# A change to a kernel

A Trainium2 kernel in Tile for eight cores. Each change is traced through the code before it is run; then its result is given, and at the end why.

## The inputs

From the reference program:

~~~python
kernel_name = 'mk_vit_tower_postln_d1_tok_img768_r4_138674'
~~~

The reference program's inputs, by name, type and shape, before any split over the cores:

~~~text
x: bfloat16 [8, 3, 512, 192]
L0_tok_freq_bands: bfloat16 [6]
L0_tok_W: bfloat16 [192, 6912]
L0_attn_w_qkv: bfloat16 [576, 192]
L0_attn_b_qkv: bfloat16 [576]
L0_attn_w_proj: bfloat16 [192, 192]
L0_attn_b_proj: bfloat16 [192]
L0_ffn_gate_w: bfloat16 [8, 192]
L0_ffn_w13: bfloat16 [8, 1024, 192]
L0_ffn_w2: bfloat16 [8, 192, 512]
L0_ffn_norm_w: bfloat16 [8, 192]
~~~

## The kernel

This version passes the check below. Parts that the changes do not touch are left out, as marked.

~~~python
from contextlib import nullcontext
import numpy as np
import concourse.bass as bass
from concourse import mybir
from concourse.kernels.custom_comms.mesh import tile_mesh_allgather_device
dt = mybir.dt
A = mybir.AluOpType
AF = mybir.ActivationFunctionType
AX = mybir.AxisListType
ET = mybir.EngineType
BF, F16, F32, I32 = dt.bfloat16, dt.float16, dt.float32, dt.int32
R8 = ("core_a", "core_b", "hbm")
ALL = [list(range(8))]
CAP = 1280.0
SLOTS = 64
SINSCALE = 6.2831845 / 65536.0
def input_shard_spec():
    return {
        "x": (R8, None, None, None),
        "L0_tok_W": (R8, None),
        "L0_ffn_w13": (R8, None, None),
        "L0_ffn_w2": (R8, None, None),
        "L0_ffn_norm_w": (R8, None),
    }
def kernel(tc, ins, outs):
    nc = tc.nc
    V, S, G, T, Y = nc.vector, nc.scalar, nc.gpsimd, nc.tensor, nc.sync
    out = outs[0]
    with tc.sbuf_pool(name="cst", bufs=1) as cst, tc.sbuf_pool(name="wk", bufs=2) as wk, \
            tc.psum_pool(name="big", bufs=2) as pbig, tc.psum_pool(name="sm", bufs=4) as psm:
        def C(shape, d, name):
            return cst.tile(shape, d, name=name)
        def W(shape, d, name, bufs=2):
            return wk.tile(shape, d, name=name, bufs=bufs)
        def SM(shape, d):
            return psm.tile(shape, d, name="sm")
        def BIG(shape=(128, 2, 512), d=F32):
            return pbig.tile(list(shape), d, name="big")
# ... lines 39 to 45 left out
        S.dma_start(out=w_r[:], in_=ins["L0_tok_W"][:, 6144:6912])
        Y.dma_start(out=x_s[:, 0:2, :], in_=xv[:, 0:2, :])
        S.dma_start(out=fqb[:], in_=ins["L0_tok_freq_bands"][:].partition_broadcast(128))
# ... lines 49 to 55 left out
        G.affine_select(out=idf[:], in_=idf[:], compare_op=A.not_equal, fill=1.0, base=0, pattern=[[-1, 128]], channel_multiplier=1)
# ... lines 57 to 82 left out
        PCS = [[0], [1, 2], [3, 4, 5]]
        mine = [C([128, 216 * len(p)], BF, f"wmine{k}") for k, p in enumerate(PCS)]
        ev = [C([128, 8, 216 * len(p)], BF, f"WT{k}") for k, p in enumerate(PCS)]
        WT = [e[:].rearrange("p r (j o) -> p r j o", o=24) for e in ev]
        WI = {i: (k, q) for k, p in enumerate(PCS) for q, i in enumerate(p)}
        dum = C([1, 1], F32, "dum")
# ... lines 89 to 107 left out
        def w_piece(pc):
            ps = SM([128, 9 * len(PCS[pc]), 24], BF)
            for q, i in enumerate(PCS[pc]):
                for s in range(2):
                    T.transpose(ps[:, 9 * q + 4 * s:9 * q + 4 * s + 4, :].rearrange("p j o -> p (j o)"), wv[:, 6 * s + i, :], idb[0:96, 0:96])
            for q, i in enumerate(PCS[pc]):
                for s in range(2):
                    T.transpose(ps[64 * s:64 * s + 64, 9 * q + 8, :], wr[:, 6 * s + i, :], idb[0:24, 0:24])
            if pc == 2:
                return lambda: V.tensor_copy(mine[pc][:], ps[:].rearrange("p j o -> p (j o)"))
            S.copy(mine[pc][:], ps[:].rearrange("p j o -> p (j o)"))
        def phase(hf, i, pool):
            hs = slice(256 * hf, 256 * hf + 256)
            ph = W([128, 9, 256], I32, "ph", 3)
            V.tensor_scalar(ph[:, 0:4, :], xT[:, 0:4, hs], fq[:, i:i + 1], None, A.mult)
            if not pool:
                V.tensor_scalar(ph[:, 4:8, :], xT[:, 0:4, hs], fq[:, i:i + 1], 16384.0, A.mult, A.add)
                V.tensor_scalar(ph[:, 8, :], xT[:, 4, hs], fq[:, i:i + 1], off[:, 0:1], A.mult, A.add)
            else:
                V.tensor_scalar(ph[:, 4:6, :], xT[:, 0:2, hs], fq[:, i:i + 1], 16384.0, A.mult, A.add)
                G.tensor_scalar(ph[:, 6:8, :], xT[:, 2:4, hs], fq[:, i:i + 1], 16384.0, A.mult, A.add)
                G.tensor_scalar(ph[:, 8, :], xT[:, 4, hs], fq[:, i:i + 1], off[:, 0:1], A.mult, A.add)
            return ph
        sins = []
        def sin(c, ph):
            ft = W([128, 9, 256], F16, "ft", 4)
            lo = ph[:].rearrange("p a b -> p (a b)").bitcast(dt.int16).rearrange("p (a b t) -> p a b t", t=2, b=256)[:, :, :, 0]
            if c == 0:
                parts = [(slice(0, 4), slice(0, 256)), (slice(4, 9), slice(0, 256))]
            elif c == 11:
                parts = [(slice(0, 9), slice(0, 128)), (slice(0, 9), slice(128, 256))]
            else:
                parts = [(slice(0, 9), slice(0, 256))]
            for a, b in parts:
                sins.append(S.activation(ft[:, a, b], lo[:, a, b], AF.Sin, scale=SINSCALE).ins)
            return ft
        def tok_mm(acc, i, ft, tts=(0, 1)):
            for tt in tts:
                for j in range(9):
                    T.matmul(acc[:, tt, :], lhsT=ft[:, j, 128 * tt:128 * tt + 128], rhs=WT[WI[i][0]][:, :, 9 * WI[i][1] + j, :],
                             start=(i == 0 and j == 0 and tt == 0), stop=(i == 5 and j == 8), skip_group_check=True)
        h16s = {}
        def h_evac(hf, acc, tts=(0, 1)):
            if hf not in h16s:
                h16s[hf] = W([128, 2, 192], F16, "h16")
            h16 = h16s[hf]
            for tt in tts:
                V.tensor_copy(h16[:, tt, :], acc[:, tt, :])
            return h16
        def h_tr(hf, h16):
            hs = slice(256 * hf, 256 * hf + 256)
            ph = SM([128, 2, 256], F16)
            for tt in range(2):
                T.transpose(ph[:, 0, 128 * tt:128 * tt + 128], h16[:, tt, 0:128], idh[:])
            for tt in range(2):
                T.transpose(ph[0:64, 1, 128 * tt:128 * tt + 128], h16[:, tt, 128:192], idh[:])
            return lambda: (V.tensor_copy(hTa[:, hs], ph[:, 0, :]), V.tensor_copy(hTb[0:64, hs], ph[0:64, 1, :]))
        def qk_mm(ps, w, qd, hs):
            hsl = slice(12 * w + 4 * qd, 12 * w + 4 * qd + 4)
            T.matmul(ps, lhsT=qwa[:, hsl, :].rearrange("p a b -> p (a b)"), rhs=hTa[:, hs], start=True, stop=False)
            T.matmul(ps, lhsT=qwb[:, hsl, :].rearrange("p a b -> p (a b)"), rhs=hTb[:, hs], start=False, stop=True)
        def qkv_qk(hf, w, q0, q1):
            hs = slice(256 * hf, 256 * hf + 256)
            ps = SM([128, q1 - q0, 256], F32)
            for qd in range(q0, q1):
                qk_mm(ps[:, qd - q0, :], w, qd, hs)
            def evac():
                if w:
                    V.tensor_copy(qkT[:, 2, q0:q1, hs], ps[:])
                else:
                    for k in range(2):
                        V.tensor_scalar(qkT[:, k, q0:q1, hs], ps[:], em[:, k:k + 1], None, A.mult)
            return evac
        def qkv_v(hf, acc):
            for tt in range(2):
                t = 2 * hf + tt
                ts = slice(128 * t, 128 * t + 128)
                ps = SM([128, 12, 17], F32)
                T.matmul(ps[:], lhsT=hTa[:, ts], rhs=qwa[:, 24:36, 0:17], start=True, stop=False)
                T.matmul(ps[:], lhsT=hTb[:, ts], rhs=qwb[:, 24:36, 0:17], start=False, stop=True)
                V.tensor_copy(Vt[:, t, :, 0:17], ps[:])
            V.tensor_copy(h32[:, 2 * hf:2 * hf + 2, :], acc[:])
        def prep_attn():
            pa = SM([128, 36, 16], BF)
            pb = SM([64, 36, 16], BF)
            for j in range(6):
                T.transpose(pa[:, 6 * j:6 * j + 6, :].rearrange("p a b -> p (a b)"), wq_s[:, j, 0:128], idb[0:96, 0:96])
                T.transpose(pb[:, 6 * j:6 * j + 6, :].rearrange("p a b -> p (a b)"), wq_s[:, j, 128:192], idb[0:96, 0:96])
            return lambda: (V.tensor_copy(qwa[:, :, 0:16], pa[:]), V.tensor_copy(qwb[0:64, :, 0:16], pb[:]))
        def prep_proj():
            pa = SM([128, 192], BF)
            pb = SM([64, 192], BF)
            for j in range(2):
                T.transpose(pa[:, 96 * j:96 * j + 96], wp_s[:, j, 0:128], idb[0:96, 0:96])
                T.transpose(pb[:, 96 * j:96 * j + 96], wp_s[:, j, 128:192], idb[0:96, 0:96])
            return lambda: (V.tensor_copy(wpa[:], pa[:]), V.tensor_copy(wpb[0:64, :], pb[:]))
        exps = []
        main = [True]
        groups = [(a, kp, hp) for a in range(2) for kp in range(2) for hp in range(6)]
        Sq, Pq, O = [], [], []
        def attn_s(a, kp, hp):
            qs = slice(256 * a, 256 * a + 256)
            Sx = BIG([128, 2, 2, 256])
            qd, k = hp // 2, hp % 2
            for kk in range(2):
                kt = 2 * kp + kk
                for j in range(2):
                    p0 = 64 * j
                    T.matmul(Sx[:, j, kk, :], lhsT=qkT[p0:p0 + 64, 2, qd, 128 * kt:128 * kt + 128],
                             rhs=qkT[p0:p0 + 64, k, qd, qs], start=True, stop=True, tile_position=(p0, 0))
            return Sx
        def attn_e(Sx):
            P = W([128, 2, 2, 256], BF, "P", 8)
            with tc.issue_after(sins[-1]) if main[0] else nullcontext():
                exps.append(S.activation(P[:].rearrange("p a b c -> p (a b c)"), Sx[:].rearrange("p a b c -> p (a b c)"), AF.Exp, scale=0.25).ins)
            return P
        def new_o():
            return SM([128, 2, 256], F32), SM([128, 256], F32)
        def attn_pv(g):
            a, kp, hp = groups[g]
            qd = hp // 2
            for kk in range(2):
                kt = 2 * kp + kk
                for j in range(4):
                    o = O[a][0][32 * j:32 * j + 32, qd, :] if qd < 2 else O[a][1][32 * j:32 * j + 32, :]
                    T.matmul(o, lhsT=Vt[:, kt, 4 * qd + j, :], rhs=Pq[g + j % 2][:, j // 2, kk, :],
                             start=(kp == 0 and kk == 0 and qd != 1), stop=(kp == 1 and kk == 1), skip_group_check=True, tile_position=(0, 32 * j))
        chunks = [(hf, i) for hf in range(2) for i in range(6)]
        idh = C([128, 128], F16, "idh")
# ... lines 237 to 239 left out
        bp_s = C([96, 2], BF, "bp_s")
        nwa = C([128, 1], BF, "nwa")
        nwb = C([128, 1], BF, "nwb")
        ltm = C([128, 8, 8], F32, "ltm")
        ones = C([128, 128], BF, "ones")
        ut = C([128, 128], BF, "ut")
        uti = C([128, 128], BF, "uti")
        iota = C([128, SLOTS], BF, "iota")
        msk = C([128, 4, 10], BF, "msk")
        def small_loads():
            Y.dma_start(out=qwb[64:65, :, 0:16], in_=ins["L0_attn_b_qkv"][:].rearrange("(a h d) -> a h d", a=1, d=16))
            Y.dma_start(out=wpb[64:65, :], in_=ins["L0_attn_b_proj"][:].unsqueeze(0))
            nwv = ins["L0_ffn_norm_w"][:, :].flatten().unsqueeze(1)
            Y.dma_start(out=g_s[:], in_=ins["L0_ffn_gate_w"][:, :])
            Y.dma_start(out=bp_s[:], in_=ins["L0_attn_b_proj"][:].rearrange("(j p) -> p j", p=96))
            Y.dma_start(out=nwa[:], in_=nwv[0:128, :])
            for k in range(2):
                Y.dma_start(out=nwb[64 * k:64 * k + 64, :], in_=nwv[128:192, :])
        def late_loads(after):
            lds = [Y.dma_start(out=w13_s[:], in_=ins["L0_ffn_w13"][:, :, :].flatten().rearrange("(m p c) -> p m c", m=8, p=128)),
                   Y.dma_start(out=w2_s[:], in_=ins["L0_ffn_w2"][:, :, :].flatten().rearrange("(j p h) -> p j h", p=96, h=512))]
            for ld in lds:
                tc.add_manual_dep(ld.ins, after.name, mybir.DependencyInfo(mybir.DependencyClass.Sync, mybir.DependencyReason.DATA), reason="after the W exchange")
            pid = Y.partition_id()
            tab = np.zeros((8, 8, 8), np.float32)
            for r in range(8):
                tab[r, :r, :] = 1.0
            ltab = nc.inline_tensor(tab.reshape(8, 64))
            Y.dma_start(out=ltm[:].rearrange("p r e -> p (r e)"), in_=ltab[bass.ds(pid, 1), :].partition_broadcast(128).rearrange("p a f -> p (a f)"))
        def late_consts():
            G.memset(ones[:], 1.0)
            G.memset(ut[:], 1.0)
            G.affine_select(out=ut[:], in_=ut[:], compare_op=A.is_gt, fill=0.0, base=0, pattern=[[1, 128]], channel_multiplier=-1)
            G.memset(uti[:], 1.0)
            G.affine_select(out=uti[:], in_=uti[:], compare_op=A.is_ge, fill=0.0, base=0, pattern=[[1, 128]], channel_multiplier=-1)
            G.iota(iota[:], pattern=[[1, SLOTS]], base=1, channel_multiplier=0, allow_small_or_imprecise_dtypes=True)
        EW1 = C([128, 8, 1536], F16, "EW1")
        EW2 = C([128, 8, 768], F16, "EW2")
        def prep_gate():
# ... lines 279 to 284 left out
            G.tensor_copy(wpx[:, :, 192], bp_s[:])
            V.tensor_reduce(gm[:], g_s[:], AX.X, A.add)
            V.tensor_scalar(gm[:], gm[:], 1.0 / 192.0, None, A.mult)
            V.tensor_scalar(gc[:], g_s[:], gm[:, 0:1], None, A.subtract)
            yield
            V.tensor_copy(gs3[:, 0, :], gc[:])
            V.tensor_tensor(gr[:], gc[:], gs3[:, 0, :], A.subtract)
            V.tensor_copy(gs3[:, 1, :], gr[:])
            V.tensor_tensor(gs3[:, 2, :], gr[:], gs3[:, 1, :], A.subtract)
            yield
            pg = SM([128, 2, 8], F32)
            T.transpose(pg[:, 0, :], gc[:, 0:128], idf[0:8, 0:8])
            T.transpose(pg[0:64, 1, :], gc[:, 128:192], idf[0:8, 0:8])
            pj = SM([96, 2, 3, 8], BF)
            for j in range(2):
                for k in range(3):
                    T.transpose(pj[:, j, k, :], gs3[:, k, 96 * j:96 * j + 96], idb[0:8, 0:8])
            yield
            gj = C([96, 2, 24], BF, "gj")
            V.tensor_copy(gj[:], pj[:].rearrange("p j k e -> p j (k e)"))
# ... lines 305 to 307 left out
            V.tensor_tensor(ghb[0:64, 8:16], pg[0:64, 1, :], ghb[0:64, 0:8], A.subtract)
            yield
            pw = SM([128, 2, 24], F32)
            for j in range(2):
                T.matmul(pw[:, 0, :], lhsT=wpx[:, j, 0:128], rhs=gj[:, j, :], start=(j == 0), stop=(j == 1), skip_group_check=True)
            for j in range(2):
                T.matmul(pw[0:65, 1, :], lhsT=wpx[:, j, 128:193], rhs=gj[:, j, :], start=False, stop=(j == 1), skip_group_check=True)
            yield
            wsum = C([128, 2, 8], F32, "wsum")
            V.tensor_reduce(wsum[:, 0, :], pw[:, 0, :].rearrange("p (k e) -> p e k", e=8), AX.X, A.add)
            V.tensor_reduce(wsum[0:65, 1, :], pw[0:65, 1, :].rearrange("p (k e) -> p e k", e=8), AX.X, A.add)
            V.tensor_copy(wga[:, 0:8], wsum[:, 0, :])
            V.tensor_copy(wgb[:, 0:8], wsum[0:65, 1, :])
            V.tensor_tensor(wga[:, 8:16], wsum[:, 0, :], wga[:, 0:8], A.subtract)
            V.tensor_tensor(wgb[:, 8:16], wsum[0:65, 1, :], wgb[:, 0:8], A.subtract)
        def prep_ffn():
            me = W([128, 2304], F16, "ft", 4)
            ps = SM([128, 8, 128], BF)
            for m in range(8):
                T.transpose(ps[:, m, :], w13_s[:, m, 0:128], idb[:])
            yield
            V.tensor_scalar(me[:, 0:1024], ps[:].rearrange("p a b -> p (a b)"), nwa[:, 0:1], None, A.mult)
            yield
            ps = SM([128, 4, 128], BF)
            for m in range(8):
                p0 = 64 * (m // 4)
                T.transpose(ps[p0:p0 + 64, m % 4, :], w13_s[:, m, 128:192], idb[:])
            yield
            V.tensor_scalar(me[:, 1024:1536], ps[:].rearrange("p a b -> p (a b)"), nwb[:, 0:1], None, A.mult)
            yield
            ps = SM([128, 4, 192], BF)
            for k in range(4):
                for j in range(2):
                    T.transpose(ps[:, k, 96 * j:96 * j + 96], w2_s[:, j, 128 * k:128 * k + 128], idb[0:96, 0:96])
            yield
            V.tensor_copy(me[:, 1536:2304], ps[:].rearrange("p a b -> p (a b)"))
            with tc.collective(replica_groups=ALL, shared_outs=[EW1[:], EW2[:]], sems=2) as cc:
                i1 = cc.remote_dma_broadcast_einops(EW1[:], me[:, 0:1536], remote_sem=cc.sems[0], repeat="R p f -> S p R f")
                i2 = cc.remote_dma_broadcast_einops(EW2[:], me[:, 1536:2304], remote_sem=cc.sems[1], repeat="R p f -> S p R f")
                cc.wait_inc(cc.sems[0], i1, acquire=[EW1[:]])
                cc.wait_inc(cc.sems[1], i2, acquire=[EW2[:]])
        def v_bound():
            V.tensor_reduce(vb[:, 0:1], Vt[:, :, :, 0:16], AX.XYZ, A.max, apply_absolute_value=True)
            V.tensor_scalar(vb[:, 0:1], vb[:, 0:1], 16.0, None, A.is_lt)
        wga = C([128, 16], F16, "wga")
        wgb = C([65, 16], F16, "wgb")
        gha = C([128, 16], F16, "gha")
        ghb = C([65, 16], F16, "ghb")
        vb = C([128, 2], F32, "vb")
        def rsqrt(v, n, name):
            ti = W([128, n], I32, name + "_i")
            y = W([128, n], F32, name + "_y")
            q = W([128, n], F32, name + "_q")
            V.tensor_scalar(ti[:], v.bitcast(I32), 1, None, A.logical_shift_right)
            V.tensor_scalar(y[:].bitcast(I32), ti[:], -1.0, 1597463007.0, A.mult, A.add)
            for _ in range(2):
                V.scalar_tensor_tensor(q[:], y[:], -0.5, y[:], A.mult, A.mult)
                V.tensor_tensor(q[:], q[:], v, A.mult)
                V.scalar_tensor_tensor(y[:], q[:], 1.5, y[:], A.add, A.mult)
            return y
        x1 = C([128, 4, 192], F32, "x1")
        wgt = C([128, 4, 8], F32, "wgt")
        z = C([128, 4, 256], F16, "z")
        zg = W([128, 2, 2, 8, 2 * SLOTS], F16, "ph", 3)
        Pm = W([128, 2, 8, 2 * SLOTS], F16, "ft", 4)
        def post_half(a):
            qs = slice(256 * a, 256 * a + 256)
            tl = slice(2 * a, 2 * a + 2)
            o16 = W([128, 2, 12, 16], F16, "o16")
            rec = W([128, 2, 12], F32, "rec")
            zs = W([128, 2, 12], F32, "zsum")
            oU = W([128, 3, 256], F16, "oU")
            V.tensor_scalar(oU[:, 0:2, :], O[a][0][:], 0.0625, None, A.mult)
            yield
            pt = SM([128, 2, 12, 32], F16)
            def norm_tr(q0, q1):
                for qt in range(2):
                    for qd in range(q0, q1):
                        T.transpose(pt[:, qt, 4 * qd:4 * qd + 4, :].rearrange("p h d -> p (h d)"), oU[:, qd, 128 * qt:128 * qt + 128], idh[:])
            def norm(q0, q1):
                hh = slice(4 * q0, 4 * q1)
                V.tensor_copy(zs[:, :, hh], pt[:, :, hh, 16])
                V.reciprocal(rec[:, :, hh], zs[:, :, hh])
                V.tensor_tensor(o16[:, :, hh, :], pt[:, :, hh, 0:16], rec[:, :, hh].unsqueeze(3).to_broadcast([128, 2, 4 * (q1 - q0), 16]), A.mult)
            norm_tr(0, 2)
            yield
            norm(0, 2)
            V.tensor_scalar(oU[:, 2, :], O[a][1][:], 0.0625, None, A.mult)
            yield
            norm_tr(2, 3)
            yield
            norm(2, 3)
            yield
            po = SM([128, 2, 256], F16)
            ov = o16[:].rearrange("p t h d -> p t (h d)")
            for qt in range(2):
                T.transpose(po[:, 0, 128 * qt:128 * qt + 128], ov[:, qt, 0:128], idh[:])
            for qt in range(2):
                T.transpose(po[0:64, 1, 128 * qt:128 * qt + 128], ov[:, qt, 128:192], idh[:])
            yield
            V.tensor_copy(oTa[:, qs], po[:, 0, :])
            V.tensor_copy(oTb[0:64, qs], po[0:64, 1, :])
            yield
            yv = W([128, 2, 192], F32, "yv")
            st = W([128, 2, 6], F32, "st")
            mv = W([128, 2, 2], F32, "mv")
            lr = W([128, 2, 8], F32, "lr")
            m8 = W([128, 2, 8], F32, "m8")
            ps = SM([128, 2, 256], F32)
            for qt in range(2):
                ts = slice(256 * a + 128 * qt, 256 * a + 128 * qt + 128)
                terms = [(oTa, wga, 16), (oTb, wgb, 16), (hTa, gha, 16), (hTb, ghb, 16)]
                for k, (l, r, n) in enumerate(terms):
                    T.matmul(ps[:, qt, 192:192 + n], lhsT=l[:, ts], rhs=r[0:l.shape[0], 0:n], start=(qt == 0 and k == 0), stop=(k == 3), skip_group_check=True)
            for qt in range(2):
                ts = slice(256 * a + 128 * qt, 256 * a + 128 * qt + 128)
                T.matmul(ps[:, qt, 0:192], lhsT=oTa[:, ts], rhs=wpa[:], start=False, stop=False, skip_group_check=True)
                T.matmul(ps[:, qt, 0:192], lhsT=oTb[:, ts], rhs=wpb[:], start=False, stop=True, skip_group_check=True)
            yield
            V.tensor_reduce(lr[:], ps[:, :, 192:208].rearrange("p q (s e) -> p q e s", e=8), AX.X, A.add)
            for qt in range(2):
                V.max(out=m8[:, qt, :], in_=lr[:, qt, :])
            V.tensor_tensor(msk[:, tl, 0:8], lr[:], m8[:, :, 1:2].to_broadcast([128, 2, 8]), A.is_ge)
            V.tensor_tensor(yv[:], ps[:, :, 0:192], h32[:, tl, :], A.add)
            for qt in range(2):
                V.bn_stats(st[:, qt, :], yv[:, qt, :])
            for qt in range(2):
                V.bn_aggr(mv[:, qt, :], st[:, qt, :])
            yield
            pq = SM([128, 2, 8], F32)
            T.matmul(pq[:], lhsT=uti[:], rhs=msk[:, tl, 0:8], start=True, stop=True)
            yield
            sl = W([128, 2, 8], BF, "sl")
            V.tensor_tensor(sl[:], pq[:], msk[:, tl, 0:8], A.mult)
            for qt in range(2):
                V.tensor_tensor(Pm[:, a, :, SLOTS * qt:SLOTS * qt + SLOTS], iota[:].unsqueeze(1).to_broadcast([128, 8, SLOTS]), sl[:, qt, :].unsqueeze(2).to_broadcast([128, 8, SLOTS]), A.is_equal)
            ve = W([128, 2, 2], F32, "ve")
            V.tensor_scalar(ve[:, 0, :], mv[:, :, 1], 1e-5, None, A.add)
            V.tensor_scalar(ve[:, 1, :], mv[:, :, 1], 1.0 + 0.25e-6, 0.25e-11, A.mult, A.add)
            rs = rsqrt(ve[:].rearrange("p a b -> p (a b)"), 4, "r1")
            for qt in range(2):
                t = 2 * a + qt
                V.tensor_scalar(z[:, t, 0:192], yv[:, qt, :], mv[:, qt, 0:1], rs[:, 2 + qt:3 + qt], A.subtract, A.mult)
                V.tensor_copy(z[:, t, 192:256], z[:, t, 128:192])
            for qt in range(2):
                t = 2 * a + qt
                G.tensor_scalar(x1[:, t, :], yv[:, qt, :], mv[:, qt, 0:1], rs[:, qt:qt + 1], A.subtract, A.mult)
            yield
            for qt in range(2):
                t = 2 * a + qt
                pgs = []
                for k in range(2):
                    pg = SM([128, 8, SLOTS], F32)
                    T.matmul(pg[:], lhsT=z[:, t, 128 * k:128 * k + 128], rhs=Pm[:, a, :, SLOTS * qt:SLOTS * qt + SLOTS], start=True, stop=True)
                    pgs.append(pg)
                yield
                V.tensor_copy(zg[:, a, 0, :, SLOTS * qt:SLOTS * qt + SLOTS], pgs[0][:])
                S.copy(zg[:, a, 1, :, SLOTS * qt:SLOTS * qt + SLOTS], pgs[1][:])
                yield
            mid = W([128, 2], F32, "mid")
            V.tensor_tensor(mid[:], m8[:, :, 0], m8[:, :, 1], A.add)
            dl = W([128, 2, 8], F32, "dl")
            V.scalar_tensor_tensor(dl[:], mid[:].unsqueeze(2).to_broadcast([128, 2, 8]), -0.5, lr[:], A.mult, A.add)
            for qt in range(2):
                S.activation(dl[:, qt, :], dl[:, qt, :], AF.Tanh, scale=rs[:, qt:qt + 1])
            V.scalar_tensor_tensor(wgt[:, tl, :], dl[:], 1.0, msk[:, tl, 0:8], A.add, A.mult)
            bz = W([128, 4], F32, "bz")
            V.tensor_reduce(bz[:, 0:1], zs[:].rearrange("p a h -> p (a h)"), AX.X, A.max)
            V.tensor_reduce(bz[:, 1:2], zs[:].rearrange("p a h -> p (a h)"), AX.X, A.min)
            V.tensor_reduce(bz[:, 2:3], sl[:].rearrange("p a e -> p (a e)"), AX.X, A.max)
            V.tensor_scalar(bz[:, 0:1], bz[:, 0:1], 3750.0, None, A.is_lt)
            V.tensor_scalar(bz[:, 1:2], bz[:, 1:2], 0.0625, None, A.is_gt)
            V.tensor_scalar(msk[:, 2 * a, 9:10], bz[:, 2:3], float(SLOTS) + 0.5, None, A.is_lt)
            V.tensor_tensor(bz[:, 0:1], bz[:, 0:1], bz[:, 1:2], A.mult)
            V.tensor_tensor(msk[:, 2 * a, 8:9], bz[:, 0:1], vb[:, 0:1], A.mult)
        cw = C([128, 4, 8], F32, "cw")
        pos = C([128, 4, 8], F32, "pos")
        bs = C([128, 8, 8], F32, "bs")
        base = C([128, 8], F32, "base")
        cwb = C([128, 4, 8], F16, "cwb")
        cnt = C([128, 10], F32, "cnt")
        fl = C([1, 2], F32, "fl")
        fli = C([1, 2], I32, "fli")
        sc1 = C([128, 4], F32, "sc1")
        allc = C([128, 8, 10], F32, "allc")
        Pw = W([128, 2, 8, 2 * SLOTS], F16, "ft", 4)
        def counts():
            pc = SM([128, 10], F32)
            for t in range(4):
                T.matmul(pc[:], lhsT=ones[:], rhs=msk[:, t, :], start=(t == 0), stop=(t == 3))
            V.tensor_copy(cnt[:], pc[:])
            tile_mesh_allgather_device(tc, allc[:], cnt[:], "R p f -> S p R f", replica_groups=ALL)
        def route():
            pp = SM([128, 8], F32)
            for t in range(4):
                T.matmul(pp[:], lhsT=ut[:], rhs=msk[:, t, 0:8], start=(t == 0), stop=(t == 3))
            V.tensor_copy(pos[:, 0, :], pp[:])
            for t in range(3):
                V.tensor_tensor(pos[:, t + 1, :], pos[:, t, :], msk[:, t, 0:8], A.add)
            yield
            if main[0]:
                V.tensor_reduce(fl[:], allc[0:1, :, 8:10].rearrange("p r e -> p e r"), AX.X, A.min)
                V.tensor_copy(fli[:], fl[:])
            V.tensor_tensor(bs[:], allc[:, :, 0:8], ltm[:], A.mult)
            V.tensor_reduce(base[:], bs[:].rearrange("p r e -> p e r"), AX.X, A.add)
            V.tensor_scalar(base[:], base[:], -1.0, CAP, A.mult, A.add)
            V.tensor_tensor(pos[:], pos[:], base[:].unsqueeze(1).to_broadcast([128, 4, 8]), A.is_lt)
            V.scalar_tensor_tensor(cw[:], pos[:], 0.5, wgt[:], A.mult, A.mult)
            V.tensor_reduce(sc1[:], cw[:], AX.X, A.add)
            V.tensor_scalar(sc1[:], sc1[:], 1.0, None, A.add)
            V.tensor_copy(cwb[:], cw[:])
            for t in range(4):
                if t % 2 == 0:
                    yield
                c = slice(SLOTS * (t % 2), SLOTS * (t % 2) + SLOTS)
                V.tensor_tensor(Pw[:, t // 2, :, c], Pm[:, t // 2, :, c], cwb[:, t, :].unsqueeze(2).to_broadcast([128, 8, SLOTS]), A.mult)
        ys = W([128, 2, 8, 192], F16, "wsag", 1)
        GU, HID = {}, {}
        def moe_up(a, e):
            wa = EW1[:, e, 0:1024].rearrange("p (m h) -> p m h", h=128)
            wb = EW1[:, e, 1024:1536].rearrange("p (m h) -> p m h", h=128)
            gu = BIG([128, 2, 4, 128])
            for j in range(4):
                for w in range(2):
                    T.matmul(gu[:, w, j, :], lhsT=wa[:, 4 * w + j, :], rhs=zg[:, a, 0, e, :], start=(j == 0), stop=False, skip_group_check=True)
            for j in range(4):
                for w in range(2):
                    T.matmul(gu[:, w, j, :], lhsT=wb[64 * w:64 * w + 64, j, :], rhs=zg[64 * w:64 * w + 64, a, 1, e, :], start=False, stop=True, skip_group_check=True)
            sg = W([128, 4, 128], F16, "sg", 3)
            with tc.issue_after(exps[-1]):
                S.activation(sg[:], gu[:, 0], AF.Silu)
            hid = W([128, 4, 128], F16, "hid", 3)
            V.tensor_tensor(hid[:], gu[:, 1], sg[:], A.mult)
            HID[a, e] = hid
        def moe_down(a, e):
            w2 = EW2[:, e, :].rearrange("p (k d) -> p k d", d=192)
            py = SM([128, 192], F32)
            for k in range(4):
                T.matmul(py[:], lhsT=HID[a, e][:, k, :], rhs=w2[:, k, :], start=(k == 0), stop=(k == 3))
            S.copy(ys[:, a, e, :], py[:])
        yo = W([128, 4, 192], F32, "wy", 1)
        PTs = {}
        def scat_prep(a):
            pt = SM([128, 8, 128], F16)
            for e in range(8):
                T.transpose(pt[:, e, :], Pw[:, a, e, :], idh[:])
            PTs[a] = W([128, 8, 128], F16, "PT")
            V.tensor_copy(PTs[a][:], pt[:])
        def final(a, dense=False):
            PT = None if dense else PTs[a]
            acc = [] if dense else [SM([128, 192], F32), SM([128, 192], F32)]
            for e in range(0 if dense else 8):
                for tt in range(2):
                    T.matmul(acc[tt][:], lhsT=PT[64 * tt:64 * tt + 64, e, :], rhs=ys[64 * tt:64 * tt + 64, a, e, :],
                             start=(e == 0), stop=(e == 7), skip_group_check=True)
            st = W([128, 2, 6], F32, "fst")
            mv = W([128, 2, 2], F32, "fmv")
            for tt in range(2):
                t = 2 * a + tt
                if not dense:
                    V.scalar_tensor_tensor(yo[:, t, :], x1[:, t, :], sc1[:, t:t + 1], acc[tt][:], A.mult, A.add)
            for tt in range(2):
                t = 2 * a + tt
                V.bn_stats(st[:, tt, :], yo[:, t, :])
            for tt in range(2):
                V.bn_aggr(mv[:, tt, :], st[:, tt, :])
            yield
            ve = W([128, 2], F32, "fve")
            V.tensor_scalar(ve[:], mv[:, :, 1], 1e-5, None, A.add)
            rs = rsqrt(ve[:], 2, "rf")
            ob = W([128, 384], BF, "ob")
            for tt in range(2):
                t = 2 * a + tt
                V.tensor_scalar(ob[:, 192 * tt:192 * tt + 192], yo[:, t, :], mv[:, tt, 0:1], rs[:, tt:tt + 1], A.subtract, A.mult)
            ag = W([128, 8, 384], BF, "ph", 3)
            tile_mesh_allgather_device(tc, ag[:], ob[:], "R p f -> S p R f", replica_groups=ALL)
            ov = out[:, :, :].rearrange("r (p t) c -> p r (t c)", t=4)
            Y.dma_start(out=ov[:, :, 384 * a:384 * a + 384], in_=ag[:])
        def run(gen, n=1):
            for _ in range(n):
                next(gen, None)
        with tc.manual_schedule(engines={ET.PE, ET.DVE, ET.Activation, ET.Pool}):
            S.activation(dum[:], dum[:], AF.Sin)
            V.memset(hTa[:], 0.0)
            pw0 = BIG()
            for k in range(7):
                T.matmul(pw0[:, k % 2, :], lhsT=hTa[:, 0:128], rhs=hTa[:], start=True, stop=True)
            G.tensor_copy(idh[:], idf[:])
            V.memset(qwa[:], 0.0)
# ... lines 597 to 601 left out
            V.memset(Vt[:], 0.0)
            V.memset(msk[:], 0.0)
            V.memset(ghb[64:65, :], 0.0)
            V.tensor_scalar(fq[:], fqb[:], 65536.0, None, A.mult)
            w_piece(0)
            x_transposes(0)
# ... lines 608 to 617 left out
            def tok_step(c):
# ... lines 619 to 644 left out
                if c == 11:
# ... lines 646 to 653 left out
                    tok_mm(accs[hf], i, fts[c], (1,))
                else:
                    tok_mm(accs[hf], i, fts[c])
                if c == 0:
# ... lines 658 to 672 left out
                if c == 10:
                    dl_["k2"] = qkv_qk(0, 1, 2, 3)
                    dl_["q2"] = qkv_qk(0, 0, 2, 3)
            with tc.collective(replica_groups=ALL, shared_outs=[e[:] for e in ev], sems=3) as cc:
                def send(k):
                    return cc.remote_dma_broadcast_einops(ev[k][:], mine[k][:], remote_sem=cc.sems[k], repeat="R p f -> S p R f")
                def recv(k, inc):
                    cc.wait_inc(cc.sems[k], inc, acquire=[ev[k][:]])
# ... lines 681 to 689 left out
            def grp(g):
                Sq.append(attn_s(*groups[g]))
                Pq.append(attn_e(Sq[g]))
# ... lines 693 to 702 left out
            grp(7)
            O.append(new_o())
            attn_pv(0)
            pf, p0, p1 = prep_ffn(), post_half(0), post_half(1)
            qe = []
            def q_pe(q0, q1):
                qe.append(qkv_qk(1, 0, q0, q1))
            def q_dve():
                qe.pop()()
            pv = {9: 2, 11: 4, 12: 6, 13: 8, 14: 10, 15: 12, 17: 14, 19: 16, 21: 18, 22: 20}
            extra = {
                8: [lambda: run(pf)],
                9: [lambda: run(pf), lambda: q_pe(0, 2)],
                10: [q_dve, lambda: run(pf)],
                11: [lambda: run(pf), lambda: run(pf)],
                12: [lambda: run(pf), lambda: q_pe(2, 3)],
                13: [q_dve],
                14: [lambda: run(p0)],
                15: [lambda: run(p0)],
                16: [lambda: run(p0)],
                17: [lambda: run(p0)],
                18: [lambda: run(p0), lambda: run(p0)],
                19: [lambda: run(p0), lambda: run(p0)],
                20: [lambda: run(p0), lambda: run(p0)],
                21: [lambda: run(p0)],
                22: [lambda: run(p0)],
                23: [lambda: run(p0), lambda: run(p1)],
            }
            for g in range(8, 24):
                grp(g)
                if g == 15:
                    O.append(new_o())
                if g in pv:
                    attn_pv(pv[g])
                for f in extra[g]:
                    f()
            attn_pv(22)
        run(p0, 2)
        for e in range(8):
            moe_up(0, e)
            run(p1, 2)
            if e == 0:
                v_bound()
                run(p0)
            if e == 7:
                run(p1, 20)
                counts()
                rt = route()
                run(rt)
            if e > 0:
                moe_down(0, e - 1)
        moe_down(0, 7)
        f0 = final(0)
        for e in range(8):
            moe_up(1, e)
            if e > 0:
                moe_down(1, e - 1)
            run(rt)
            if e == 2:
                scat_prep(0)
            if e in (4, 5):
                run(f0)
        moe_down(1, 7)
        run(f0, 9)
        scat_prep(1)
        f1 = final(1)
        run(f1, 9)
        def row_max(t):
            ts = slice(128 * t, 128 * t + 128)
            mx = W([128, 12], F32, "rec")
            nm = W([128, 12, 32], F16, "o16")
            V.memset(nm[:], 0.0)
            for hp in range(6):
                qd, k = hp // 2, hp % 2
                Sx = BIG([128, 2, 512])
                for j in range(2):
                    p0 = 64 * j
                    T.matmul(Sx[:, j, :], lhsT=qkT[p0:p0 + 64, k, qd, ts], rhs=qkT[p0:p0 + 64, 2, qd, :], start=True, stop=True, tile_position=(p0, 0))
                V.tensor_reduce(mx[:].rearrange("p (q j k) -> p q j k", j=2, k=2)[:, qd, :, k], Sx[:], AX.X, A.max)
            V.tensor_scalar(nm[:, :, 16], mx[:], -1.0 / 64.0, None, A.mult)
            pn = SM([128, 3, 128], F16)
            for qd in range(3):
                T.transpose(pn[:, qd, :], nm[:, 4 * qd:4 * qd + 4, :].rearrange("p h d -> p (h d)"), idh[:])
            for k in range(2):
                V.scalar_tensor_tensor(qkT[:, k, :, ts], pn[:], em[:, k:k + 1], qkT[:, k, :, ts], A.mult, A.add)
        def moe_dense():
            zT = W([128, 2, 512], F16, "P", 8)
# ... lines 790 to 794 left out
            for t in range(4):
                V.tensor_scalar(yo[:, t, :], x1[:, t, :], sc1[:, t:t + 1], None, A.mult)
            for e in range(8):
                wa = EW1[:, e, 0:1024].rearrange("p (m h) -> p m h", h=128)
# ... lines 799 to 801 left out
                for j in range(4):
                    gu = BIG()
                    for w in range(2):
                        T.matmul(gu[:, w, :], lhsT=wa[:, 4 * w + j, :], rhs=zT[:, 0, :], start=True, stop=False)
                    for w in range(2):
                        T.matmul(gu[:, w, :], lhsT=wb[64 * w:64 * w + 64, j, :], rhs=zT[64 * w:64 * w + 64, 1, :], start=False, stop=True)
                    sg = W([128, 512], F16, "sg", 3)
                    S.activation(sg[:], gu[:, 0, :], AF.Silu)
                    V.tensor_tensor(hid[:, j, :], gu[:, 1, :], sg[:], A.mult)
                for tp in range(2):
                    py = SM([128, 2, 192], F32)
                    for q in range(2):
                        t = 2 * tp + q
                        for k in range(4):
                            T.matmul(py[:, q, :], lhsT=hid[:, k, 128 * t:128 * t + 128], rhs=w2[:, k, :], start=(q == 0 and k == 0), stop=(k == 3), skip_group_check=True)
                    for q in range(2):
                        t = 2 * tp + q
                        V.scalar_tensor_tensor(yo[:, t, :], py[:, q, :], cw[:, t, e:e + 1], yo[:, t, :], A.mult, A.add)
        main[0] = False
        soft = nc.values_load(fli[0:1, 0:1], min_val=0, max_val=256)
        slot = nc.values_load(fli[0:1, 1:2], min_val=0, max_val=256)
        with tc.If(soft + slot < 512):
            with tc.If(soft < 256):
                for t in range(4):
                    row_max(t)
                for a in range(2):
# ... lines 828 to 832 left out
                    run(post_half(a), 20)
                counts()
                run(route(), 2)
            moe_dense()
            for a in range(2):
                run(final(a, True), 9)
~~~

## The check

Each version is built for the chip and then run in the instruction-level simulator with its race detector on. The run must end, and the outputs must be finite and agree with the reference within bounds. A version can fail by a data race, a semaphore race, a deadlock, NaN or inf, wrong values, a read of memory that it has not written, or a refusal by the build. The simulator fills memory that was never written with NaN and refuses most reads of bytes that still belong to an earlier tile. Tile gives a tile its slot at its first write; tiles of one tag take their slots in the order in which the code first writes them, while other ready work may be reordered; a deadlock over slots is found when the kernel is built.

## Change 1, to the kernel above

~~~diff
--- before.py
+++ after.py
@@ -246,6 +246,8 @@
         uti = C([128, 128], BF, "uti")
         iota = C([128, SLOTS], BF, "iota")
         msk = C([128, 4, 10], BF, "msk")
+        nhalf = C([128, 4], F32, "nhalf")
+        G.memset(nhalf[:], -0.5)
         def small_loads():
             Y.dma_start(out=qwb[64:65, :, 0:16], in_=ins["L0_attn_b_qkv"][:].rearrange("(a h d) -> a h d", a=1, d=16))
             Y.dma_start(out=wpb[64:65, :], in_=ins["L0_attn_b_proj"][:].unsqueeze(0))
@@ -355,15 +357,8 @@
         ghb = C([65, 16], F16, "ghb")
         vb = C([128, 2], F32, "vb")
         def rsqrt(v, n, name):
-            ti = W([128, n], I32, name + "_i")
             y = W([128, n], F32, name + "_y")
-            q = W([128, n], F32, name + "_q")
-            V.tensor_scalar(ti[:], v.bitcast(I32), 1, None, A.logical_shift_right)
-            V.tensor_scalar(y[:].bitcast(I32), ti[:], -1.0, 1597463007.0, A.mult, A.add)
-            for _ in range(2):
-                V.scalar_tensor_tensor(q[:], y[:], -0.5, y[:], A.mult, A.mult)
-                V.tensor_tensor(q[:], q[:], v, A.mult)
-                V.scalar_tensor_tensor(y[:], q[:], 1.5, y[:], A.add, A.mult)
+            G.tensor_tensor(y[:], v, nhalf[:, 0:n], A.pow)
             return y
         x1 = C([128, 4, 192], F32, "x1")
         wgt = C([128, 4, 8], F32, "wgt")
@@ -377,7 +372,12 @@
             rec = W([128, 2, 12], F32, "rec")
             zs = W([128, 2, 12], F32, "zsum")
             oU = W([128, 3, 256], F16, "oU")
-            V.tensor_scalar(oU[:, 0:2, :], O[a][0][:], 0.0625, None, A.mult)
+            def evac_o(dst, src):
+                if a:
+                    S.activation(dst, src, AF.Copy, scale=0.0625)
+                else:
+                    V.tensor_scalar(dst, src, 0.0625, None, A.mult)
+            evac_o(oU[:, 0:2, :], O[a][0][:])
             yield
             pt = SM([128, 2, 12, 32], F16)
             def norm_tr(q0, q1):
@@ -392,7 +392,7 @@
             norm_tr(0, 2)
             yield
             norm(0, 2)
-            V.tensor_scalar(oU[:, 2, :], O[a][1][:], 0.0625, None, A.mult)
+            evac_o(oU[:, 2, :], O[a][1][:])
             yield
             norm_tr(2, 3)
             yield
@@ -429,22 +429,22 @@
                 V.max(out=m8[:, qt, :], in_=lr[:, qt, :])
             V.tensor_tensor(msk[:, tl, 0:8], lr[:], m8[:, :, 1:2].to_broadcast([128, 2, 8]), A.is_ge)
             V.tensor_tensor(yv[:], ps[:, :, 0:192], h32[:, tl, :], A.add)
-            for qt in range(2):
-                V.bn_stats(st[:, qt, :], yv[:, qt, :])
-            for qt in range(2):
-                V.bn_aggr(mv[:, qt, :], st[:, qt, :])
             yield
             pq = SM([128, 2, 8], F32)
             T.matmul(pq[:], lhsT=uti[:], rhs=msk[:, tl, 0:8], start=True, stop=True)
             yield
+            for qt in range(2):
+                V.bn_stats(st[:, qt, :], yv[:, qt, :])
+            for qt in range(2):
+                V.bn_aggr(mv[:, qt, :], st[:, qt, :])
             sl = W([128, 2, 8], BF, "sl")
             V.tensor_tensor(sl[:], pq[:], msk[:, tl, 0:8], A.mult)
-            for qt in range(2):
-                V.tensor_tensor(Pm[:, a, :, SLOTS * qt:SLOTS * qt + SLOTS], iota[:].unsqueeze(1).to_broadcast([128, 8, SLOTS]), sl[:, qt, :].unsqueeze(2).to_broadcast([128, 8, SLOTS]), A.is_equal)
             ve = W([128, 2, 2], F32, "ve")
             V.tensor_scalar(ve[:, 0, :], mv[:, :, 1], 1e-5, None, A.add)
             V.tensor_scalar(ve[:, 1, :], mv[:, :, 1], 1.0 + 0.25e-6, 0.25e-11, A.mult, A.add)
             rs = rsqrt(ve[:].rearrange("p a b -> p (a b)"), 4, "r1")
+            for qt in range(2):
+                V.tensor_tensor(Pm[:, a, :, SLOTS * qt:SLOTS * qt + SLOTS], iota[:].unsqueeze(1).to_broadcast([128, 8, SLOTS]), sl[:, qt, :].unsqueeze(2).to_broadcast([128, 8, SLOTS]), A.is_equal)
             for qt in range(2):
                 t = 2 * a + qt
                 V.tensor_scalar(z[:, t, 0:192], yv[:, qt, :], mv[:, qt, 0:1], rs[:, 2 + qt:3 + qt], A.subtract, A.mult)
@@ -461,16 +461,12 @@
                     T.matmul(pg[:], lhsT=z[:, t, 128 * k:128 * k + 128], rhs=Pm[:, a, :, SLOTS * qt:SLOTS * qt + SLOTS], start=True, stop=True)
                     pgs.append(pg)
                 yield
-                V.tensor_copy(zg[:, a, 0, :, SLOTS * qt:SLOTS * qt + SLOTS], pgs[0][:])
+                if a:
+                    S.copy(zg[:, a, 0, :, SLOTS * qt:SLOTS * qt + SLOTS], pgs[0][:])
+                else:
+                    V.tensor_copy(zg[:, a, 0, :, SLOTS * qt:SLOTS * qt + SLOTS], pgs[0][:])
                 S.copy(zg[:, a, 1, :, SLOTS * qt:SLOTS * qt + SLOTS], pgs[1][:])
                 yield
-            mid = W([128, 2], F32, "mid")
-            V.tensor_tensor(mid[:], m8[:, :, 0], m8[:, :, 1], A.add)
-            dl = W([128, 2, 8], F32, "dl")
-            V.scalar_tensor_tensor(dl[:], mid[:].unsqueeze(2).to_broadcast([128, 2, 8]), -0.5, lr[:], A.mult, A.add)
-            for qt in range(2):
-                S.activation(dl[:, qt, :], dl[:, qt, :], AF.Tanh, scale=rs[:, qt:qt + 1])
-            V.scalar_tensor_tensor(wgt[:, tl, :], dl[:], 1.0, msk[:, tl, 0:8], A.add, A.mult)
             bz = W([128, 4], F32, "bz")
             V.tensor_reduce(bz[:, 0:1], zs[:].rearrange("p a h -> p (a h)"), AX.X, A.max)
             V.tensor_reduce(bz[:, 1:2], zs[:].rearrange("p a h -> p (a h)"), AX.X, A.min)
@@ -480,6 +476,14 @@
             V.tensor_scalar(msk[:, 2 * a, 9:10], bz[:, 2:3], float(SLOTS) + 0.5, None, A.is_lt)
             V.tensor_tensor(bz[:, 0:1], bz[:, 0:1], bz[:, 1:2], A.mult)
             V.tensor_tensor(msk[:, 2 * a, 8:9], bz[:, 0:1], vb[:, 0:1], A.mult)
+            yield
+            mid = W([128, 2], F32, "mid")
+            V.tensor_tensor(mid[:], m8[:, :, 0], m8[:, :, 1], A.add)
+            dl = W([128, 2, 8], F32, "dl")
+            V.scalar_tensor_tensor(dl[:], mid[:].unsqueeze(2).to_broadcast([128, 2, 8]), -0.5, lr[:], A.mult, A.add)
+            for qt in range(2):
+                S.activation(dl[:, qt, :], dl[:, qt, :], AF.Tanh, scale=rs[:, qt:qt + 1])
+            V.scalar_tensor_tensor(wgt[:, tl, :], dl[:], 1.0, msk[:, tl, 0:8], A.add, A.mult)
         cw = C([128, 4, 8], F32, "cw")
         pos = C([128, 4, 8], F32, "pos")
         bs = C([128, 8, 8], F32, "bs")
@@ -520,7 +524,7 @@
                 if t % 2 == 0:
                     yield
                 c = slice(SLOTS * (t % 2), SLOTS * (t % 2) + SLOTS)
-                V.tensor_tensor(Pw[:, t // 2, :, c], Pm[:, t // 2, :, c], cwb[:, t, :].unsqueeze(2).to_broadcast([128, 8, SLOTS]), A.mult)
+                (G if t > 1 else V).tensor_tensor(Pw[:, t // 2, :, c], Pm[:, t // 2, :, c], cwb[:, t, :].unsqueeze(2).to_broadcast([128, 8, SLOTS]), A.mult)
         ys = W([128, 2, 8, 192], F16, "wsag", 1)
         GU, HID = {}, {}
         def moe_up(a, e):
@@ -534,8 +538,7 @@
                 for w in range(2):
                     T.matmul(gu[:, w, j, :], lhsT=wb[64 * w:64 * w + 64, j, :], rhs=zg[64 * w:64 * w + 64, a, 1, e, :], start=False, stop=True, skip_group_check=True)
             sg = W([128, 4, 128], F16, "sg", 3)
-            with tc.issue_after(exps[-1]):
-                S.activation(sg[:], gu[:, 0], AF.Silu)
+            S.activation(sg[:], gu[:, 0], AF.Silu)
             hid = W([128, 4, 128], F16, "hid", 3)
             V.tensor_tensor(hid[:], gu[:, 1], sg[:], A.mult)
             HID[a, e] = hid
@@ -552,14 +555,16 @@
             for e in range(8):
                 T.transpose(pt[:, e, :], Pw[:, a, e, :], idh[:])
             PTs[a] = W([128, 8, 128], F16, "PT")
-            V.tensor_copy(PTs[a][:], pt[:])
+            S.copy(PTs[a][:], pt[:])
         def final(a, dense=False):
-            PT = None if dense else PTs[a]
             acc = [] if dense else [SM([128, 192], F32), SM([128, 192], F32)]
             for e in range(0 if dense else 8):
+                if e == 7:
+                    yield
                 for tt in range(2):
-                    T.matmul(acc[tt][:], lhsT=PT[64 * tt:64 * tt + 64, e, :], rhs=ys[64 * tt:64 * tt + 64, a, e, :],
+                    T.matmul(acc[tt][:], lhsT=PTs[a][64 * tt:64 * tt + 64, e, :], rhs=ys[64 * tt:64 * tt + 64, a, e, :],
                              start=(e == 0), stop=(e == 7), skip_group_check=True)
+            yield
             st = W([128, 2, 6], F32, "fst")
             mv = W([128, 2, 2], F32, "fmv")
             for tt in range(2):
@@ -709,64 +714,77 @@
                 qe.append(qkv_qk(1, 0, q0, q1))
             def q_dve():
                 qe.pop()()
-            pv = {9: 2, 11: 4, 12: 6, 13: 8, 14: 10, 15: 12, 17: 14, 19: 16, 21: 18, 22: 20}
+            pv = {9: 2, 11: 4, 12: 6, 13: 8, 14: 10, 15: 12, 16: 14, 18: 16, 20: 18, 22: 20}
             extra = {
-                8: [lambda: run(pf)],
-                9: [lambda: run(pf), lambda: q_pe(0, 2)],
-                10: [q_dve, lambda: run(pf)],
-                11: [lambda: run(pf), lambda: run(pf)],
-                12: [lambda: run(pf), lambda: q_pe(2, 3)],
-                13: [q_dve],
-                14: [lambda: run(p0)],
-                15: [lambda: run(p0)],
-                16: [lambda: run(p0)],
-                17: [lambda: run(p0)],
-                18: [lambda: run(p0), lambda: run(p0)],
-                19: [lambda: run(p0), lambda: run(p0)],
-                20: [lambda: run(p0), lambda: run(p0)],
+                8: [lambda: run(pf, 2)],
+                9: [lambda: run(pf, 2)],
+                10: [lambda: run(pf), lambda: q_pe(0, 2)],
+                11: [q_dve],
+                12: [],
+                13: [lambda: q_pe(2, 3)],
+                14: [lambda: run(p0), q_dve],
+                15: [lambda: run(p0, 2)],
+                16: [lambda: run(p0, 2)],
+                17: [lambda: run(p0, 2)],
+                18: [lambda: run(p0, 2)],
+                19: [lambda: run(p0, 2)],
+                20: [],
                 21: [lambda: run(p0)],
-                22: [lambda: run(p0)],
+                22: [],
                 23: [lambda: run(p0), lambda: run(p1)],
             }
+            run(pf)
             for g in range(8, 24):
                 grp(g)
                 if g == 15:
+                    run(p0)
                     O.append(new_o())
                 if g in pv:
                     attn_pv(pv[g])
                 for f in extra[g]:
                     f()
+            S.activation(dum[:], dum[:], AF.Silu)
+            run(p0)
             attn_pv(22)
-        run(p0, 2)
-        for e in range(8):
-            moe_up(0, e)
-            run(p1, 2)
-            if e == 0:
-                v_bound()
-                run(p0)
-            if e == 7:
-                run(p1, 20)
-                counts()
-                rt = route()
-                run(rt)
-            if e > 0:
-                moe_down(0, e - 1)
-        moe_down(0, 7)
-        f0 = final(0)
-        for e in range(8):
-            moe_up(1, e)
-            if e > 0:
-                moe_down(1, e - 1)
-            run(rt)
-            if e == 2:
-                scat_prep(0)
-            if e in (4, 5):
-                run(f0)
-        moe_down(1, 7)
-        run(f0, 9)
-        scat_prep(1)
-        f1 = final(1)
-        run(f1, 9)
+            run(p0, 2)
+            run(p1)
+            for e in range(8):
+                moe_up(0, e)
+                run(p1, 0 if e == 0 else 1)
+                if e == 7:
+                    counts()
+                if e > 0:
+                    moe_down(0, e - 1)
+                run(p1)
+                if e == 0:
+                    v_bound()
+                if e in (1, 2):
+                    run(p0)
+            rt = route()
+            f0, f1 = final(0), final(1)
+            for e in range(8):
+                moe_up(1, e)
+                if e == 0:
+                    moe_down(0, 7)
+                    run(p1)
+                    run(rt)
+                else:
+                    moe_down(1, e - 1)
+                if e == 3:
+                    run(rt, 2)
+                if e == 4:
+                    scat_prep(0)
+                    run(rt)
+                if e == 5:
+                    run(f0, 2)
+                if e == 6:
+                    run(f0, 2)
+                    scat_prep(1)
+                if e == 7:
+                    run(f0)
+                    run(f1)
+            moe_down(1, 7)
+            run(f1, 9)
         def row_max(t):
             ts = slice(128 * t, 128 * t + 128)
             mx = W([128, 12], F32, "rec")
~~~

### Trace

1. The hunks, in order.
- `nhalf` is a new constant tile `[128, 4]` F32, filled by `G.memset(nhalf[:], -0.5)`.
- `rsqrt` becomes one `G.tensor_tensor(..., A.pow)`; tags `_i` and `_q` go.
- `evac_o`: for a=1 the O banks are emptied on the ACT queue instead of the DVE queue.
- bn_stats/bn_aggr move past the `pq` matmul; the `Pm` build moves past `rsqrt`.
- The first `zg` copy is on ACT for a=1.
- The `bz`/`msk` block moves ahead of `mid`/`dl`/`wgt`, with a new `yield` between.
- `Pw` for t=2,3 is on Pool; `issue_after` is dropped from Silu; the PT copy is on ACT.
- `final` reads `PTs[a]` late and gains two yields.
- `pv`, `extra`, the calls to `run`, and both MoE loops are redrawn; the loops now lie inside `manual_schedule`.

2. `nhalf` and `rsqrt`. Who writes the exponent? `G.memset(nhalf[:], -0.5)` writes all four columns in the code before any `rsqrt` call. The widths used are n=4 and n=2, so `nhalf[:, 0:n]` stays in bounds. `ve` and `fve` are SBUF tiles, so Pool reads no PSUM. Whether Pool accepts `pow` the Trainium skill does not say; this remains a small uncertainty.

3. `evac_o` and the `zg` copies. ScalarE may read PSUM and write SBUF, and O is F32. The scale is 0.0625 on either engine, so the value is the same. Tile adds the cross-engine waits. This closes.

4. `bn_stats` now comes after the `pq` step. Its source `yv` is written in the earlier step, and `st`/`mv` are first written here, with their first readers below them. `Pm` is written before the `z`/`Pm` matmuls of the next step. Order is kept.

5. The steps of `post_half` after the change, counted by yields: s1 evac O[a][0]; s2 `pt`, norm_tr(0,2); s3 norm(0,2), evac O[a][1]; s4 norm_tr(2,3); s5 norm(2,3); s6 `po`; s7 oTa/oTb; s8 `ps`; s9 lr, msk, yv; s10 `pq`; s11 bn, rsqrt, Pm, z, x1; s12 two `pg` for qt=0; s13 copies; s14 two `pg` for qt=1; s15 copies; s16 `bz` and msk columns 8, 9; s17 mid, dl, wgt. That is sixteen yields, and the generator ends in s17.

6. PSUM tag `sm`, four slots, against the new schedule.
- g=14: s1 frees O[0][0]; the qk tile is emptied by `q_dve`.
- g=15: s2 takes `pt`, `attn_pv(12)` takes O[1][0]; O[0][1] is still live, so three are held. s3 frees O[0][1].
- g=16: s5 frees `pt`, s6 takes `po`. g=17: s7 frees `po`, s8 takes `ps`.
- g=18: `attn_pv(16)` (hp=4, qd=2) first writes O[1][1]; s9 frees `ps`; s10 takes `pq`: three held.
- g=19: s11 frees `pq`; s12 takes two `pg`: exactly four.
- g=20: `attn_pv(18)` only adds to O[1]. g=21: s13 frees both `pg`.
- g=23: s14 takes two, again four with both O[1] tiles; p1's s1 frees O[1][0].

No allocation waits on a later release on its own queue. There is no deadlock here.

7. Are the O banks complete when emptied? O[1][0] takes groups 12, 14, 18, 20; `22: 20` issues the last at g=22, and p1's s1 comes at g=23. O[1][1] takes groups 16 and 22; `attn_pv(22)` precedes p1's s3, at e=0. Both hold.

8. `prep_ffn` has five yields and six steps. Its runs now are 1 before g=8, 2 at g=8, 2 at g=9, 1 at g=10: six, so the send is reached. Part of its surroundings is left out, but this body is printed.

9. The moved `bz` block ends with `V.tensor_tensor(msk[:, 2 * a, 8:9], bz[:, 0:1], vb[:, 0:1], A.mult)`. Who writes `vb`? The printed writer is `v_bound`, first by `V.tensor_reduce(vb[:, 0:1], Vt[...])`. Is it called before p0's s16?

Runs of p0 in the old code: g=14 to 17 give 4, g=18 to 20 give 6, g=21 to 23 give 3, then `run(p0, 2)`: 15. At e=0 `v_bound()` ran, then `run(p0)` made step 16, the tail. There `vb` was written first.

Runs of p0 in the new code, cumulative: g=14: 1. g=15: `run(p0)` before `new_o`: 2, then `run(p0, 2)`: 4. g=16: 6. g=17: 8. g=18: 10. g=19: 12. g=21: 13. g=23: 14. After the loop, `run(p0)`: 15. After `attn_pv(22)`, `run(p0, 2)`: 17.

So s16 and s17 of p0 are both emitted ahead of the MoE loop. `v_bound()` comes only at `if e == 0:` inside that loop. The calls `if e in (1, 2): run(p0)` find an exhausted generator, and `next(gen, None)` does nothing.

10. Can anything still order the write first? The read in s16 and the reduce in `v_bound` are both VectorE instructions inside `manual_schedule`, which lists `ET.DVE`; the read stands earlier in the code, so the later write can only wait for it. `vb` is a `cst` tile with `bufs=1` and no printed memset. A memset among lines 597 to 601 would fill it, but those lines are not printed; the printed code gives no first write before the read. At that read the tile has not even had the first write that gives it a slot.

11. The remaining places. p1: s1 at g=23, s2 before the loop, s3 at e=0, two steps per e from 1 to 6 up to s15, s16 at e=7 before `counts()`, s17 after it; `vb` is then written. `route`: s1 at e=0, s2 and s3 at e=3, s4 at e=4; `scat_prep(0)` follows s3 and `scat_prep(1)` follows s4. `final(0)` has four steps, done at e=6, and starts after `scat_prep(0)`. `final(1)` runs its first step at e=7 after `moe_down(1, 6)`, and its e=7 matmul after `moe_down(1, 7)`. These close.

12. Weighing. The slot counts, the O banks and the new engine placements close. The count of p0 does not: it reaches `vb[:, 0:1]` in its step 16, two calls before `v_bound` is emitted, on every schedule. The forecast is a read of memory never written, met at that multiply; NaN in the soft flag would only follow it. The residual doubt is an unprinted fill of `vb`, and Pool's `pow`.

Verdict before the run: it reads memory that it has not written, or goes out of bounds (chance of passing: 7 in 100).

### Result

The version read memory that it had not written, or went out of bounds.

~~~text
concourse.bass_interp.WorkerFailure: Worker process crashed during simulation: 2 (exit code 1), 4 (exit code 1), 5 (exit code 1), 6 (exit code 1), 7 (exit code 1)
Worker 2 raised RuntimeError: Attempt to read data for sbuf tensor vb_181 (id: 56) accessed memory that's uninitialized
(The other workers' errors are in this exception's `raised`, and on stderr.)
~~~

## Trying a fix

Steps 9 and 10 found it: `vb_181`, the uninitialized SBUF tensor that worker 2 names, is read by p0's sixteenth step before `v_bound()` is emitted. The repair must put that call, once, after the last `Vt` write and ahead of `run(p0, 2)`; every change 1 move then stays.

~~~diff
--- before.py
+++ after.py
@@ -747,4 +747,5 @@
             run(p0)
             attn_pv(22)
+            v_bound()
             run(p0, 2)
             run(p1)
@@ -757,6 +758,4 @@
                     moe_down(0, e - 1)
                 run(p1)
-                if e == 0:
-                    v_bound()
                 if e in (1, 2):
                     run(p0)
~~~

On the DVE queue both `v_bound` instructions now precede the multiply of p0's step 16, and p1's step 16 comes later still. `Vt` has likely been complete since the unprinted lines, as `attn_pv(22)` is already emitted. No PSUM slot is added. The `z` build, which waits for `rsqrt`, stands earlier on that queue, so Pool's `pow` likely ran already. The remaining risk is a fault hidden in the MoE loops or the values, and it weighs little. Chance of passing: 86 in 100.

The patched version passed the check.

The run confirms that the earlier `v_bound()` supplies the first write; the patched version was not run on a chip. The patch cures the fault. It gives up having `moe_up(0, 0)` ahead of the two `v_bound` instructions. "The repair must put that call" there is too strong: p0's steps 16 and 17 could instead be left to `if e in (1, 2): run(p0)`. `Vt` being complete by then was a guess at unprinted lines.

## Why change 1 failed

The deciding rule, that memory must be written before it is read, is the stated check. Before the change, `v_bound()` stood ahead of the `run(p0)` at e=0 that made the tail step, and that protected the read. A chip would multiply by leftover SBUF bytes, and that flag reaches `counts` and `soft`, so the fallback choice would be unreliable (not run).

The trace in hindsight. The forecast was right, and by the real cause. Steps 9 and 10 decided it. Recounted, the sixteen yields, the old total of 15, the six `prep_ffn` steps and the slot counts agree with the code.

One detail is false. Step 12 says "two calls before `v_bound` is emitted"; after `run(p0, 2)` the code still calls `run(p1)`, `moe_up(0, e)`, `run(p1, 0)` (no steps) and `run(p1)` before `v_bound()`.

The doubt about lines 597 to 601 is settled: nothing filled `vb[:, 0:1]`. The patched version keeps `A.pow` on Pool, so build and simulator accept it; for a chip this is not run. No second fault showed.

To carry over. When a change adds a yield to a generator, moves code across a yield, or alters how often or where the generator is advanced, count the steps up to each call site again, and check that every tile written outside the generator (here `vb`) is written before the step that reads it.
